# A change to a kernel

A Trainium2 kernel in raw Bass. Each change is traced through the code before it is run; then its result is given, and at the end why.

## The inputs

From the reference program:

~~~python
kernel_name = 'mk_gnn_preln_d2_gnn_r8_14eea4'
~~~

The reference program's inputs, by name, type and shape:

~~~text
x: float32 [12500, 32]
src: int32 [400000]
dst: int32 [400000]
edge_attr_32: float32 [400000, 32]
edge_attr_4: float32 [400000, 4]
edge_weight: float32 [400000]
L1_gnn_W1: float32 [32, 64]
L1_gnn_b1: float32 [64]
L1_gnn_W2: float32 [64, 256]
L1_gnn_b2: float32 [256]
L1_gnn_si_w0: float32 [8, 8]
L1_gnn_si_w1: float32 [8, 8]
~~~

## The kernel

This version passes the check below. Parts that the changes do not touch are left out, as marked.

~~~python
from contextlib import ExitStack
import concourse.bass as bass
from concourse import mybir
P = 128
G = 5
SUP = G * P
HALF = SUP // 2
WIN = 32
R0 = 6
R1 = 6
MUL = 8
D = 4 * MUL
HID = 64
BLK = MUL * MUL
WN = 4 * BLK
PC = 5 * MUL
C110 = 3 ** -0.5
PEG = 3
GB = 8
GT = G - 1
JG = 4
# ... lines 22 to 24 left out
I32 = mybir.dt.int32
ALU = mybir.AluOpType
ACT = mybir.ActivationFunctionType
AX = mybir.AxisListType.X
def largest_divisor(n, most):
    return max(k for k in range(1, most + 1) if n % k == 0)
def gnn_two_layers(nc, x, src_t, src_pe, dst_flat, dst_t, ew_t, sh_t, ft, w1_2, b1_2, w2_2, si_mat, iota,
                   rows, ident, stacked, b2_2, marks, out):
    N = x.shape[0]
    S = src_t.shape[0]
    T = S * G
    NP = largest_divisor(N, 125)
    J = N // NP
    GR = J // JG
    GU = largest_divisor(GR, 5)
    CH = GR // GU
    SPP = largest_divisor(S, 125)
    SK = S // SPP
    NWIN = -(-N // WIN)
    AW = NWIN * WIN + WIN
    NC = -(-N // (GB * P))
# ... lines 46 to 51 stand in the diff
        return b + (r - k) // ring, (r - k) % ring
    with ExitStack() as ctx:
        def sb(name, shape, dt=F32):
            return ctx.enter_context(nc.sbuf_tensor(name, shape, dt))
        def psum(name, shape):
            return ctx.enter_context(nc.psum_tensor(name, shape, F32))
        def sem(name):
            return ctx.enter_context(nc.semaphore(name))
        def sems(name, ring):
            return [sem(f"{name}{r}") for r in range(ring)]
        h0_dram = nc.dram_tensor("h0_table", [N, D], F32).ap()
        h1_dram = nc.dram_tensor("h1_table", [N, D], F32).ap()
        base_dram = nc.dram_tensor("base_table", [S], I32).ap()
        key_dram = nc.dram_tensor("key_table", [S, 1, P], F32).ap()
        span_dram = nc.dram_tensor("span_table", [S], I32).ap()
        w_ps = psum("w_ps", [P, 2, 3, 512])
        hp_ps = psum("hp_ps", [P, 512])
# ... lines 69 to 74 left out
        fold_ps = w_ps[:].rearrange("p q k n -> p (q k) n")
        total0_ps = [fold_ps[0:D, PEG + q, 0:WIN] for q in range(2)]
        hidden_ps = [w_ps[:, q, 2, 0:HALF] for q in range(2)]
        iota_ps, rows_ps = hp_ps[:, 0:WIN], hp_ps[:, WIN:WIN + GB]
        acc = sb("acc", [D, AW])
        x_sb = sb("x_sb", [NP, J * D])
        big = sb("big", [P, max(J * D, KD)])
# ... lines 82 to 91 stand in the diff
        base_bc = sb("base_bc", [P, S], I32)
        least, most = sb("least", [SPP, SK]), sb("most", [SPP, SK])
        least_i, span_i = sb("least_i", [SPP, SK], I32), sb("span_i", [SPP, SK], I32)
        iota_sb = sb("iota_sb", [P, WIN])
        rows_sb = sb("rows_sb", [P, GB])
# ... lines 97 to 108 left out
        idx = sb("idx", [P, R0, G], I32)
# ... lines 110 to 122 left out
        parts = stage_flat[:, 0:3 * KD // 2].bitcast(BF16).rearrange("p (t c b d) -> p t c b d", t=3, c=NC, b=GB)
        flat_parts = parts.rearrange("p t c b d -> p t (c b d)")
        table = big[:, 0:KD]
        table_halves = [slice(0, KD // 2), slice(KD // 2, KD)]
        pick = [prod[:, t].rearrange("p g i c -> p (g i c)")[:, 0:GB * P // 2].bitcast(BF16).rearrange(
            "p (b e) -> p b e", b=GB) for t in range(PEG)]
# ... lines 129 to 134 stand in the diff
            sem(n) for n in ("x_in", "dst_in", "dstt_in", "const_in", "part_in"))
        key_cut, key_out, consts_ready = sem("key_cut"), sem("key_out"), sem("consts_ready")
        reduced, table_ready, tab_out, tab_in, rel_ready = (
            sem(n) for n in ("reduced", "table_ready", "tab_out", "tab_in", "rel_ready"))
        cleared, ones_set = sem("cleared"), sem("ones_set")
        w2_scaled, bias_step, bias_ready = sem("w2_scaled"), sem("bias_step"), sem("bias_ready")
        norm_step, var_step, var_ready, std_ready, h_ready, h_out = (
            sem(n) for n in ("norm_step", "var_step", "var_ready", "std_ready", "h_ready", "h_out"))
        act_staged, pool_staged, folded, added = ([sem(f"{n}{layer}") for layer in (0, 1)] for n in (
            "act_staged", "pool_staged", "folded", "added"))
        res_out = sem("res_out")
        si_scaled, feat_staged, turned, turned_copied, si_done, si_added = (
            sem(n) for n in ("si_scaled", "feat_staged", "turned", "turned_copied", "si_done", "si_added"))
        idx0_in, z0_in, ew_in = (sems(n, R0) for n in ("idx0_in", "z0_in", "ew_in"))
        msg0_ready, sum0_ready, acc0_done = sem("msg0_ready"), sem("sum0_ready"), sem("acc0_done")
        keys_in = [sem(f"keys_in{r}") for r in range(PEG)]
        table_padded, table_in, split_act, split_dve = (
# ... lines 152 to 165 stand in the diff
                for r in range(ring):
                    body(b, r, None)
            for s in range(full * ring, S + lag):
                body(s // ring, s % ring, s)
        def groups(eng, body):
            for k in range(GU):
                body(k, k, True, 0)
            if GR > GU:
                with eng.Fori(1, GR // GU) as g:
                    for k in range(GU):
                        body(g * GU + k, k, False, g)
        assert JG * D == P and G == 5 and 4 * WN == 1024
        def stage_columns(op, n, k, js, staged):
            for j in js:
                col = acc[:, 0:N].rearrange("r (p j) -> r j p", p=NP)[:, bass.ds(n * JG + j, 1), :]
                last = op(stage[j * D:(j + 1) * D, k:k + 1], col)
            last.then_inc(staged, 1)
        span_ready = sem("span_ready")
        wide_free, wide_in, wide_z = ([sem(f"{n}{layer}") for layer in (0, 1)] for n in ("wide_free", "wide_in", "wide_z"))
        wide_step, wide_hot, wide_sum = ([sem(f"{n}{layer}") for layer in (0, 1)] for n in ("wide_step", "wide_hot", "wide_sum"))
        wide_added = [sem("wide_added0"), sem("wide_added1")]
        wide_partial, wide_reduced = sem("wide_partial"), sem("wide_reduced")
        def if_wide(eng):
            eng.wait_ge(span_ready, 1)
            return eng.If(eng.value_load(span_max[0:1, 0:1], min_val=0, max_val=N - 1) >= WIN)
        block = ctx.enter_context(nc.Block())
        @block.sync
# ... lines 193 to 199 stand in the diff
                           (w2_sb, w2_2), (si_raw, si_mat), (b2_sb, b2_2), (marks_sb, marks)):
                sp.dma_start(to[:], of).then_inc(const_in, 16)
            def store_features(turn, dram):
                for c in range(CH):
                    sp.wait_ge(h_ready, turn * CH + c + 1)
                    cols = slice(c * J // CH * D, (c + 1) * J // CH * D)
                    sp.dma_start(dram.rearrange("(p j) d -> p (j d)", p=NP)[:, cols], big[0:NP, cols]).then_inc(h_out, 16)
# ... lines 207 to 224 stand in the diff
                sp.dma_start(base_dram.rearrange("(p k) -> p k", p=SPP), least_i[:]).then_inc(tab_out, 16)
                sp.dma_start(span_dram.rearrange("(p k) -> p k", p=SPP), span_i[:]).then_inc(tab_out, 16)
                load_piece(2)
                sp.wait_ge(tab_out, 32)
                sp.dma_start(base_row[:], base_dram.rearrange("(a s) -> a s", a=1)).then_inc(tab_in, 16)
                sp.dma_start(span_row[:], span_dram.rearrange("(a s) -> a s", a=1)).then_inc(tab_in, 16)
                sp.dma_start(base_bc[:], base_dram.rearrange("(a s) -> a s", a=1).to_broadcast([P, S])
                             ).then_inc(tab_in, 16)
                load_piece(3)
            def load_keys(n, r, s):
                if s is None or s >= PEG:
                    sp.wait_ge(pick_ready, n - PEG + 1)
                    sp.nop(nofuse=True)
                sp.dma_start(key[:, r % PEG, :], key_dram[n].to_broadcast([P, P])).then_inc(keys_in[r % PEG], 16)
            def load0(b, r, s):
                n = b * R0 + r
                if s is None or s >= R0:
                    sp.wait_ge(z0_in[r], b * 16 * GT)
                    sp.nop(nofuse=True)
                    sp.wait_ge(msg0_ready, n - R0 + 1)
                    sp.nop(nofuse=True)
                sp.dma_start(idx[:, r, :], src_t[n]).then_inc(idx0_in[r], 16)
# ... lines 247 to 256 left out
            def wide_loads(layer, loads):
                with if_wide(sp):
                    with sp.Fori(0, S) as n:
                        sp.wait_ge(wide_free[layer], n + 1)
                        for to, of in loads:
                            sp.dma_start(to, of[n]).then_inc(wide_in[layer], 16)
                    sp.wait_ge(wide_free[layer], S + 1)
            wide_loads(0, [(idx[:, 0, :], src_t), (ew_sb[:, 0, :], ew_t)])
            store_features(1, h1_dram)
            def load1(b, r, s):
                n = b * R1 + r
# ... lines 268 to 274 stand in the diff
                sp.dma_start(ft_sb[:, r, :], ft[n]).then_inc(ft_in[r], 16)
# ... lines 276 to 292 stand in the diff
                    if s is None or s >= ring:
# ... lines 294 to 300 stand in the diff
                return gather
            pool.wait_ge(ones_set, 2)
# ... lines 303 to 309 stand in the diff
                        pool.wait_ge(wide_in[layer], (n + 1) * 16 * loads)
                        pool.nop(nofuse=True)
                        for u in range(G):
                            pool.indirect_dma_start(
                                z[:, 0, u, :], None, rows,
                                bass.IndirectOffsetOnAxis(ap=idx[:, 0, u:u + 1], axis=0)).then_inc(wide_z[layer], 16)
            wide_gathers(0, h0_dram, 2)
            def pool_stages(layer):
                pool.wait_ge((acc0_done, acc1_done)[layer], S)
                with if_wide(pool):
                    pool.wait_ge(wide_free[layer], S + 1)
                def stage_share(n, k, first, g):
                    if not first:
                        pool.wait_ge(folded[layer], n - GU + 1)
                        pool.nop(nofuse=True)
                    stage_columns(pool.tensor_copy, n, k, (3,), pool_staged[layer])
# ... lines 326 to 335 stand in the diff
        def _(act):
            act.wait_ge(var_ready, 1)
            nc.scalar.activation(st_std[:], st_eps[:], ACT.Sqrt).then_inc(std_ready, 1)
            act.wait_ge(const_in, 16 * 10)
            nc.scalar.activation(si_sb[:], si_raw[:], ACT.Copy, scale=MUL ** -0.5).then_inc(si_scaled, 1)
            for t, n in ((w2_sb, MUL), (b2_sb, 2 * MUL)):
                cols = t[:].rearrange("p (i c) -> p i c", i=n)[:, :, 0:MUL]
                nc.scalar.activation(cols, cols, ACT.Copy, scale=C110).then_inc(w2_scaled, 1)
            nc.scalar.activation(iota_ps, iota_sb[:], ACT.Copy).then_inc(consts_ready, 1)
            nc.scalar.activation(rows_ps, rows_sb[:], ACT.Copy).then_inc(consts_ready, 1)
            act.wait_ge(table_in, 16 * (4 + (N % P > 0)))
            for t in range(2):
                for h, half in enumerate(table_halves):
                    if t > 0:
                        act.wait_ge(split_dve, h + 1)
                    nc.scalar.activation(flat_parts[:, t, half], table[:, half], ACT.Copy).then_inc(split_act, 1)
            def weigh(b, r, s):
                n = b * R0 + r
                act.wait_ge(ew_in[r], (b + 1) * 16)
                act.wait_ge(z0_in[r], (b + 1) * 16 * GT)
                for u in range(G):
                    if u == GT:
                        act.wait_ge(selected, n + 1)
                    last = nc.scalar.activation(z[:, r, u, :], z[:, r, u, :], ACT.Copy, scale=ew_sb[:, r, u:u + 1])
                last.then_inc(msg0_ready, 1)
# ... lines 361 to 364 left out
            def act_stages(staged, folded):
                def stage_share(n, k, first, g):
                    if not first:
                        act.wait_ge(folded, n - GU + 1)
# ... lines 369 to 374 left out
            def stage_feat(n, k, first, g):
                if k == 0:
                    act.wait_ge(h_ready, g + CH + 1)
                    if not first:
                        act.nop(nofuse=True)
                if not first:
                    act.wait_ge(turned, n - GU + 1)
                    act.nop(nofuse=True)
                nc.scalar.activation(feat[0:NP, k], big[0:NP, bass.ds(n * JG * D, JG * D)], ACT.Copy
                                     ).then_inc(feat_staged, 1)
            def copy_turned(n, k):
                act.wait_ge(turned, n + 1)
                nc.scalar.activation(stage[:, k], fold_ps[:, k, 0:NP], ACT.Copy
                                     ).then_inc(turned_copied, 1)
            def si_copies(n, k, first, g):
                stage_feat(n, k, first, g)
                if not first or k >= 1:
                    copy_turned(n - 1, (k - 1) % GU)
            groups(act, si_copies)
# ... lines 394 to 401 stand in the diff
            def relu(b, r, s):
                n = b * R1 + r
                if s is None or s < S:
                    if s == 0:
                        act.wait_ge(ones_set, 2)
                    act.wait_ge(hidpre_ready, n + 1)
                    if s is None or s >= 2:
# ... lines 409 to 412 left out
                bv, v = before(b, r, R1, 1)
                if s is None or s >= 2:
                    act.wait_ge(hot1_ready, n - 1)
                for u in range(G):
# ... lines 417 to 430 stand in the diff
                    act.wait_ge(hidpre_ready, n + S + 1)
                    act.nop(nofuse=True)
                    relu_hidden(0).then_inc(hid_ready, 1)
                    act.wait_ge(wide_z[1], (n + 1) * 16 * G)
                    act.nop(nofuse=True)
                    act.wait_ge(wide_in[1], (n + 1) * 48)
                    act.nop(nofuse=True)
# ... lines 438 to 441 left out
        def _(pe):
            def sum0(b, r, s):
# ... lines 444 to 447 left out
                if s is None or s < S:
                    pe.wait_ge(pick_ready, n + 1)
                    if s is None or s >= PEG:
                        pe.wait_ge(selected, n - PEG + 1)
                    for blk in range(GB):
                        for t in range(3):
                            mm = pe.matmul(fold_ps[:, k, 0:NC * D], pick[k][:, blk, :], parts[:, t, :, blk, :],
                                           start=(blk == 0 and t == 0), stop=(blk == GB - 1 and t == 2))
                    mm.then_inc(picked, 1)
                if s is None or s >= 4:
# ... lines 458 to 461 left out
                    for u in range(G):
                        mm = pe.matmul(total0_ps[v % 2], z[:, v, u, :], onehot[:, v, u, :],
# ... lines 464 to 474 left out
            def wide_sums0(turn):
                for u in range(G):
                    mm = pe.matmul(total0_ps[0], z[:, 0, u, :], onehot[:, 0, u, :],
# ... lines 478 to 510 left out
            def weights(q):
                for k, cols in enumerate((2 * WN, 2 * WN, WN)):
                    rows = slice(32 * k, 32 * k + 3)
                    pe.matmul(w_ps[:, q, k, 0:cols], ones_sb[rows, :], b2_rows[rows, 0:cols], start=True, stop=False)
                for j in range(2):
                    for k in range(2):
                        half = slice(k * HID, (k + 1) * HID)
                        pe.matmul(w_ps[:, q, k, j * WN:(j + 1) * WN], hid[half, q, j * P:(j + 1) * P], w2_sb[half, :],
                                  start=False, stop=(j == 1))
                for k in range(2):
                    half = slice(k * HID, (k + 1) * HID)
                    mm = pe.matmul(w_ps[half, q, 2, 0:WN], hid[half, q, 2 * P:HALF], w2_sb[half, :], start=False, stop=True)
                return mm
            def window_sums(r, v):
                quarter = MUL * PC // 4
                def columns(u):
                    return prod[:, v, u].rearrange("p i c -> p (i c)")
# ... lines 528 to 534 left out
                for k in range(4):
                    cols = slice(k * quarter, (k + 1) * quarter)
                    mm = pe.matmul(sums_ps[part(k), cols], onehot[:, r, G - 1, :], columns(G - 1)[:, cols],
# ... lines 538 to 542 left out
            def edge_layer(b, r, s):
                n = b * R1 + r
                q = r % 2
                if s == 0:
                    pe.wait_ge(si_added, GR)
                    pe.wait_ge(bias_ready, 1)
                if s is None or 2 <= s <= S + 1:
                    pe.wait_ge(wts_used, n - 1)
                elif s >= S + 2:
                    pe.wait_ge(acc1_done, n - 5)
# ... lines 553 to 558 stand in the diff
                    pe.wait_ge(hot1_ready, n - 2)
                    if s is None or s >= 4:
                        pe.wait_ge(sum1_reduced, n - 3)
                    window_sums(v, v % 3).then_inc(sum1_ready, 1)
                if s is None or s < S:
                    pe.wait_ge(hid_ready, n + 1)
                if s is None or s >= 4:
                    pe.wait_ge(sum1_reduced, n - 3)
                    total = fold_sums(q, q)
                if s is None or s < S:
# ... lines 569 to 575 stand in the diff
                hidden(0, 0).then_inc(hidpre_ready, 1)
                pe.wait_ge(hid_ready, n + S + 1)
                pe.nop(nofuse=True)
                weights(0).then_inc(wts_ready, 1)
            def wide_sums1(turn):
                window_sums(0, 0).then_inc(wide_partial, 1)
                pe.wait_ge(wide_reduced, turn + 1)
                pe.nop(nofuse=True)
                return fold_sums(0, 0)
            wide_sums(1, wide_weights, wide_sums1)
            folds(1)
        @block.vector
# ... lines 588 to 605 stand in the diff
                nc.vector.tensor_tensor(columns(squares), columns(big), columns(big), ALU.mult).then_inc(norm_step, 1)
            def normalise(turn, step):
                dve.wait_ge(norm_step, step)
                nc.vector.tensor_reduce(st_var[:], view(squares), AX, ALU.add).then_inc(var_step, 1)
                dve.wait_ge(var_step, turn * 2 + 1)
                nc.vector.tensor_scalar(st_eps[:], st_var[:], 1.0 / D, EPS, ALU.mult, ALU.add).then_inc(var_ready, 1)
# ... lines 612 to 614 left out
                for c in range(CH):
                    cols = slice(c * J // CH, (c + 1) * J // CH)
                    nc.vector.scalar_tensor_tensor(
                        view(big)[:, cols], view(big)[:, cols], 0.0,
                        st_inv[:, cols].unsqueeze(2).to_broadcast([NP, J // CH, D]),
                        ALU.max, ALU.mult).then_inc(h_ready, 1)
            dve.wait_ge(part_in, 16)
# ... lines 622 to 631 stand in the diff
            nc.vector.tensor_copy(least_i[:], least[:]).then_inc(table_ready, 1)
            nc.vector.tensor_tensor(span_i[:], most[:], least[:], ALU.subtract).then_inc(table_ready, 1)
            dve.wait_ge(dstt_in, 16)
            dve.wait_ge(tab_in, 48)
            nc.vector.tensor_tensor(rel_sb[:].rearrange("p (s g) -> p s g", g=G),
                                    rel_sb[:].bitcast(I32).rearrange("p (s g) -> p s g", g=G),
                                    base_bc[:].unsqueeze(2).to_broadcast([P, S, G]),
                                    ALU.subtract).then_inc(rel_ready, 1)
            nc.vector.tensor_reduce(span_max[:], span_row[:], AX, ALU.max).then_inc(span_ready, 1)
            dve.wait_ge(rel_ready, 1)
            dve.wait_ge(const_in, 16 * 10)
            for t in range(2):
                for h, half in enumerate(table_halves):
                    dve.wait_ge(split_act, t * 2 + h + 1)
                    rest = flat_parts[:, 2, half] if t else table[:, half]
# ... lines 647 to 649 left out
            first, second = b2_rest[:, 0], b2_rest[:, 1]
            nc.vector.tensor_copy(b2_rows[:], b2_sb[:]).then_inc(bias_step, 1)
            dve.wait_ge(bias_step, 1)
            nc.vector.tensor_tensor(first, b2_sb[:], b2_rows[:], ALU.subtract).then_inc(bias_step, 1)
            dve.wait_ge(bias_step, 2)
            nc.vector.tensor_copy(b2_rows[:], first).then_inc(bias_step, 1)
# ... lines 656 to 671 left out
            def take_sums(n, s, base, done, total_ps):
                if s is None or s >= 1:
                    dve.wait_ge(done, n)
                at = acc[:, bass.ds(base, WIN)]
# ... lines 676 to 684 left out
            def select_group(n, b, r):
                k = r % PEG
                done = n * 3
# ... lines 688 to 701 left out
            def layer0(b, r, s):
# ... lines 703 to 707 left out
                if s is None or 3 <= s <= S + 2:
                    bv, v = before(b, r, R0, 3)
# ... lines 710 to 718 left out
            def wide_supertiles(layer, before, last_add, total_ps, between=lambda turn: None):
                free, stepped, hot, summed = wide_free[layer], wide_step[layer], wide_hot[layer], wide_sum[layer]
                added = wide_added[layer]
                with if_wide(dve):
# ... lines 723 to 725 left out
                    with dve.Fori(0, S) as n:
# ... lines 727 to 732 left out
                        nc.vector.tensor_tensor(wide_dst[:], rel, base_bc[:, bass.ds(n, 1)].to_broadcast([P, G]),
                                                ALU.add).then_inc(stepped, 1)
                        dve.wait_ge(stepped, n * 3 + 2)
                        nc.vector.tensor_tensor(wide_dst[:], wide_dst[:], wide_near[:], ALU.add).then_inc(stepped, 1)
                        dve.wait_ge(stepped, n * 3 + 3)
                        dve.nop(nofuse=True)
                        with dve.Fori(0, NWIN) as w:
                            turn = n * NWIN + w
                            nc.vector.tensor_tensor(
                                onehot[:, 0], iota_sb[:].unsqueeze(1).to_broadcast([P, G, WIN]),
                                wide_dst[:].unsqueeze(2).to_broadcast([P, G, WIN]), ALU.is_equal).then_inc(hot, 1)
# ... lines 744 to 746 left out
                            nc.vector.tensor_scalar(wide_dst[:], wide_dst[:], float(-WIN), None, ALU.add
                                                    ).then_inc(added, 1)
                            at = acc[:, bass.ds(w * WIN, WIN)]
                            nc.vector.tensor_tensor(at, at, total_ps, ALU.add).then_inc(added, 1)
                            dve.wait_ge(added, turn * 2 + 2)
                            dve.nop(nofuse=True)
                        dve.engine_nop().then_inc(free, 1)
            def wide_messages0(n):
                dve.wait_ge(wide_in[0], (n + 1) * 32)
# ... lines 756 to 776 stand in the diff
            def reduce_sums(k):
                nc.vector.tensor_reduce(reduced_sb[:, k, :, 0],
                                        sums_i[:, :, 0:2 * MUL].rearrange("p i (b o) -> p o i b", b=2),
                                        mybir.AxisListType.XY, ALU.add)
# ... lines 781 to 787 stand in the diff
                cf = coef[:, q].rearrange("p g i c -> p (g i) c")
                pr = prod[:, v].rearrange("p g i c -> p (g i) c")
                z_g = z[:, r].rearrange("p g (i c) -> p g i c", c=4)
                z_s = z[:, r].rearrange("p g (i c) -> p (g i) c", c=4)[:, :, 0:1]
                sh1 = sh_sb[:, r, :, 1:4]
                nc.vector.tensor_tensor(vsh[:], z_g[:, :, :, 1:4], sh1.unsqueeze(2).to_broadcast([P, G, MUL, 3]),
                                        ALU.mult).then_inc(prod_step, 1)
                step(1)
                nc.vector.tensor_reduce(cf[:, :, 0], vsh[:].rearrange("p g i m -> p (g i) m"), AX, ALU.add
                                        ).then_inc(prod_step, 1)
                dve.wait_ge(wts_ready, ready)
                nc.vector.tensor_tensor(p011[:].rearrange("p g i o -> p (g i) o"), wts[:, :, 2 * MUL:3 * MUL],
                                        z_s.to_broadcast([P, G * MUL, MUL]), ALU.mult).then_inc(prod_step, 1)
                take()
                dve.wait_ge(coef_ready, n + 1)
                nc.vector.tensor_tensor(pr[:, :, 2 * MUL:PC].rearrange("p e (m o) -> p e m o", m=3),
                                        wts[:, :, 3 * MUL:4 * MUL].unsqueeze(2).to_broadcast([P, G * MUL, 3, MUL]),
                                        cf[:, :, 2:5].unsqueeze(3).to_broadcast([P, G * MUL, 3, MUL]), ALU.mult)
                step(2)
                nc.vector.tensor_tensor(pr[:, :, 0:2 * MUL].rearrange("p e (b o) -> p e b o", b=2),
# ... lines 808 to 813 stand in the diff
                reduce()
                step(4)
# ... lines 816 to 826 stand in the diff
                        take_sums(n - 4, None if s is None else s - 4, base, acc1_done, total1_ps[q])
                def reduce():
# ... lines 829 to 852 stand in the diff
    from concourse.bass_utils import run_bass_kernel_spmd
    a = {k: np.ascontiguousarray(v) for k, v in inputs.items()}
    N, E = a["x"].shape[0], a["src"].shape[0]
    S = E // SUP
    assert S * SUP == E
# ... lines 858 to 900 left out
~~~

## The check

Each version is built for the chip and then run in the instruction-level simulator with its race detector on. The run must end, and the outputs must be finite and agree with the reference within bounds. A version can fail by a data race, a semaphore race, a deadlock, NaN or inf, wrong values, a read of memory that it has not written, or a refusal by the build. The simulator fills memory that was never written with NaN and refuses most reads of bytes that still belong to an earlier tile. The race detector takes semaphore waits and drains, with what follows from them, as order. Queue order serves between TensorE's matmuls and transposes, except in the row-tile case below; on another engine it does not order a compute instruction's write after an earlier compute instruction's read, whatever the distance. It also counts as data races, when nothing orders them, two engines on one PSUM bank and 32-partition quadrant, reads included; two matmuls from different row tiles of one tiling mode into one bank and quadrant; and two Pool instructions in which different Q7 cores both read or both write the same 16 partitions, the cores being counted from each operand's start partition. A wait on an engine's compute instruction covers its earlier compute instructions. Most reads of SBUF or PSUM bytes last written under another tensor's name are refused, padding included.

## Change 1, to the kernel above

~~~diff
--- before.py
+++ after.py
@@ -46,6 +46,12 @@
     KD = NC * GB * D
     assert NC * D <= 512
     assert J % JG == 0 and S // R0 >= 2 and GU >= 2
+    def on_pe(r):
+        return r % 2 == 0
+    def nth(b, r, k=0):
+        return (b - 1) * (R1 // 2) + (r + k) // 2
+    def arrivals(b, r):
+        return 16 * (G + b * (GT if on_pe(r) else G))
     def uses(r):
         return S // R0 + (1 if r < S % R0 else 0)
     def before(b, r, ring, k):
@@ -82,10 +88,10 @@
         st_sum, st_neg, st_var = (sb(n, [NP, J]) for n in ("st_sum", "st_neg", "st_var"))
         st_eps, st_std, st_inv = (sb(n, [NP, J]) for n in ("st_eps", "st_std", "st_inv"))
         stage_flat = sb("stage", [P, max(GU * NP, 3 * KD // 2)])
-        squares = sb("squares", [NP, J * D])
+        squares = sb("squares", [P, J * D])
         stage = stage_flat[:, 0:GU * NP].rearrange("p (k n) -> p k n", k=GU)
         feat = sb("feat", [P, max(GU, PEG), JG * D])
-        dst_sb = sb("dst_sb", [SPP, SK * SUP], I32)
+        dst_sb = sb("dst_sb", [P, SK * SUP], I32)
         rel_sb = sb("rel_sb", [P, T])
         base_row, span_row = sb("base_row", [1, S], I32), sb("span_row", [1, S], I32)
         span_max = sb("span_max", [1, 1], I32)
@@ -129,6 +135,11 @@
         group_prod = prod[:, 0].rearrange("p g i c -> p (g i c)")[:, GB * P // 2:GB * P // 2 + NC * D].rearrange(
             "p (c d) -> p c d", d=D)
         key = feat
+        picked_ps = hp_ps[:, 0:NC * D]
+        pick1 = [squares[:, t * GB * P // 2:(t + 1) * GB * P // 2].bitcast(BF16).rearrange("p (b e) -> p b e", b=GB)
+                 for t in range(PEG)]
+        key1 = dst_sb[:, 0:PEG * P].bitcast(F32).rearrange("p (t e) -> p t e", t=PEG)
+        group1_id, group1_hot = sb("group1_id", [P, 1], I32), sb("group1_hot", [P, NC], I32)
         key_part, key_low = sb("key_part", [SPP, SK * P], I32), sb("key_low", [SPP, SK * P])
         group_id, group_hot = sb("group_id", [P, 1], I32), sb("group_hot", [P, NC])
         x_in, dst_in, dstt_in, const_in, part_in = (
@@ -152,14 +163,18 @@
             sem(n) for n in ("table_padded", "table_in", "split_act", "split_dve"))
         pick_ready, picked, group_step, selected = (
             sem(n) for n in ("pick_ready", "picked", "group_step", "selected"))
+        keys1_in = [sem(f"keys1_in{t}") for t in range(PEG)]
+        table1_in, split1_act, split1_dve = sem("table1_in"), sem("split1_act"), sem("split1_dve")
+        pick1_ready, picked1, group1_step, selected1 = (
+            sem(n) for n in ("pick1_ready", "picked1", "group1_step", "selected1"))
         idx1_in, z1_in, sh_in, ft_in = (sems(n, R1) for n in ("idx1_in", "z1_in", "sh_in", "ft_in"))
         hidpre_ready, hid_ready, wts_ready, wts_used = (
             sem(n) for n in ("hidpre_ready", "hid_ready", "wts_ready", "wts_used"))
         coef_ready, hot1_ready, near_ready = (sem(n) for n in ("coef_ready", "hot1_ready", "near_ready"))
         prod_step, msg1_ready, sum1_ready, sum1_reduced, acc1_done = (
             sem(n) for n in ("prod_step", "msg1_ready", "sum1_ready", "sum1_reduced", "acc1_done"))
-        def supertiles(eng, ring, body, lag=0):
-            full = S // ring
+        def supertiles(eng, ring, body, lag=0, written_out=0):
+            full = S // ring - written_out
             for s in range(ring):
                 body(0, s, s)
             with eng.Fori(1, full) as b:
@@ -193,7 +208,7 @@
         def _(sp):
             sp.dma_start(x_sb[:], x.rearrange("(p j) d -> p (j d)", p=NP)).then_inc(x_in, 16)
             sp.dma_start(key_part[:], src_pe.rearrange("(p k) e -> p (k e)", p=SPP)).then_inc(part_in, 16)
-            sp.dma_start(dst_sb[:],
+            sp.dma_start(dst_sb[0:SPP],
                          dst_flat.rearrange("(p e) -> p e", p=SPP)).then_inc(dst_in, 16)
             sp.dma_start(rel_sb[:].bitcast(I32), dst_t).then_inc(dstt_in, 16)
             for to, of in ((iota_sb, iota), (rows_sb, rows), (id_sb, ident), (stacked_sb, stacked), (w1_sb, w1_2), (b1_sb, b1_2),
@@ -207,18 +222,21 @@
             sp.wait_ge(key_cut, 2)
             sp.dma_start(key_dram.rearrange("(p k) a e -> p (k a e)", p=SPP), key_low[:]).then_inc(key_out, 16)
             store_features(0, h0_dram)
+            def load_blocks(rows, first, last):
+                return sp.dma_start(table[:, first * D:last * D].rearrange("a (k d) -> a k d", d=D),
+                                    rows[first * P:last * P].rearrange("(k a) d -> a k d", a=P))
+            def load_last_block(rows):
+                whole = N // P
+                return sp.dma_start(table[0:N - whole * P, whole * D:(whole + 1) * D], rows[whole * P:N])
             def load_tables():
                 whole = N // P
                 cuts = [q * whole // 4 for q in range(5)]
                 def load_piece(q):
-                    sp.dma_start(table[:, cuts[q] * D:cuts[q + 1] * D].rearrange("a (k d) -> a k d", d=D),
-                                 h0_dram[cuts[q] * P:cuts[q + 1] * P].rearrange("(k a) d -> a k d", a=P)
-                                 ).then_inc(table_in, 16)
+                    load_blocks(h0_dram, cuts[q], cuts[q + 1]).then_inc(table_in, 16)
                 sp.wait_ge(h_out, 16 * CH)
                 sp.wait_ge(table_padded, 1)
                 if whole * P < N:
-                    sp.dma_start(table[0:N - whole * P, whole * D:(whole + 1) * D], h0_dram[whole * P:N]
-                                 ).then_inc(table_in, 16)
+                    load_last_block(h0_dram).then_inc(table_in, 16)
                 load_piece(0)
                 load_piece(1)
                 sp.wait_ge(table_ready, 2)
@@ -268,7 +286,9 @@
                 if s is not None and s < R1:
                     sp.wait_ge(z0_in[r], uses(r) * 16 * GT)
                 else:
-                    sp.wait_ge(z1_in[r], b * 16 * G)
+                    sp.wait_ge(z1_in[r], arrivals(b - 1, r))
+                    if on_pe(r) and (s is None or s >= 2 * R1):
+                        sp.wait_ge(selected1, nth(b, r) - R1 // 2 + 1)
                 sp.dma_start(idx[:, r, :], src_t[n]).then_inc(idx1_in[r], 16)
                 if s is None or s >= R1:
                     sp.wait_ge(hidpre_ready, n - R1 + 1)
@@ -276,17 +296,31 @@
                 if s is None or s >= R1:
                     sp.wait_ge(msg1_ready, n - R1 + 1)
                 sp.dma_start(sh_sb[:, r].rearrange("p g c -> p (g c)"), sh_t[n]).then_inc(sh_in[r], 16)
-            supertiles(sp, R1, load1)
+                if s == R1 - 1:
+                    sp.wait_ge(feat_staged, GR)
+                    sp.wait_ge(h_out, 32 * CH)
+                    load_blocks(h1_dram, 0, N // P).then_inc(table1_in, 16)
+                    if N % P:
+                        load_last_block(h1_dram).then_inc(table1_in, 16)
+                    for k in range(PEG):
+                        sp.dma_start(key1[:, k, :], key_dram[R1 + 2 * k].to_broadcast([P, P])).then_inc(keys1_in[k], 16)
+                if on_pe(r) and (s is None or R1 <= s < S - R1):
+                    sp.wait_ge(pick1_ready, nth(b, r) + 1)
+                    sp.nop(nofuse=True)
+                    sp.dma_start(key1[:, r // 2, :], key_dram[n + R1].to_broadcast([P, P])).then_inc(keys1_in[r // 2], 16)
+            supertiles(sp, R1, load1, written_out=1)
             wide_loads(1, [(idx[:, 0, :], src_t), (ft_sb[:, 0, :], ft), (sh_sb[:, 0].rearrange("p g c -> p (g c)"), sh_t)])
-            sp.wait_ge(added[1], GR)
-            sp.dma_start(out.rearrange("(p j) d -> p (j d)", p=NP), x_sb[:]).then_inc(res_out, 16)
-            sp.wait_ge(res_out, 16)
+            for c in range(CH):
+                cols = slice(c * GU * JG * D, (c + 1) * GU * JG * D)
+                sp.wait_ge(added[1], (c + 1) * GU)
+                sp.dma_start(out.rearrange("(p j) d -> p (j d)", p=NP)[:, cols], x_sb[:, cols]).then_inc(res_out, 16)
+            sp.wait_ge(res_out, 16 * CH)
         @block.gpsimd
         def _(pool):
             pool.memset(acc[:], 0.0).then_inc(cleared, 1)
             pool.memset(one_sb[:], 1.0).then_inc(ones_set, 1)
             pool.memset(ones_sb[:], 1.0).then_inc(ones_set, 1)
-            def gathers(ring, rows, idx_in, z_in, used, tiles):
+            def gathers(ring, rows, idx_in, z_in, used, tiles_of):
                 def gather(b, r, s):
                     n = b * ring + r
                     pool.wait_ge(idx_in[r], (b + 1) * 16)
@@ -294,7 +328,7 @@
                         pool.nop(nofuse=True)
                         pool.wait_ge(used, n - ring + 1)
                     pool.nop(nofuse=True)
-                    for u in range(tiles):
+                    for u in range(tiles_of(r, s)):
                         pool.indirect_dma_start(
                             z[:, r, u, :], None, rows,
                             bass.IndirectOffsetOnAxis(ap=idx[:, r, u:u + 1], axis=0)).then_inc(z_in[r], 16)
@@ -303,7 +337,7 @@
             pool.nop(nofuse=True)
             pool.wait_ge(h_out, 16 * CH)
             pool.memset(table[:, N // P * D:KD], 0.0).then_inc(table_padded, 1)
-            supertiles(pool, R0, gathers(R0, h0_dram, idx0_in, z0_in, sum0_ready, GT))
+            supertiles(pool, R0, gathers(R0, h0_dram, idx0_in, z0_in, sum0_ready, lambda r, s: GT))
             def wide_gathers(layer, rows, loads):
                 with if_wide(pool):
                     with pool.Fori(0, S) as n:
@@ -326,10 +360,11 @@
                 groups(pool, stage_share)
             pool_stages(0)
             pool.wait_ge(folded[0], GR)
-            pool.memset(acc[:], 0.0).then_inc(cleared, 1)
             pool.wait_ge(h_out, 32 * CH)
             pool.nop(nofuse=True)
-            supertiles(pool, R1, gathers(R1, h1_dram, idx1_in, z1_in, msg1_ready, G))
+            def tiles1(r, s):
+                return GT if on_pe(r) and (s is None or s >= R1) else G
+            supertiles(pool, R1, gathers(R1, h1_dram, idx1_in, z1_in, msg1_ready, tiles1), written_out=1)
             wide_gathers(1, h1_dram, 3)
             pool_stages(1)
         @block.scalar
@@ -394,8 +429,10 @@
             copy_turned(GR - 1, GU - 1)
             def relu_hidden(q):
                 return nc.scalar.activation(hid[:, q], hidden_ps[q], ACT.Relu, bias=b1_sb[:])
-            def scale_rows(n, r, q):
+            def scale_rows(n, r, q, before_last=lambda: None):
                 for u in range(G):
+                    if u == GT:
+                        before_last()
                     last = nc.scalar.activation(coef[:, q, u, :, 1:5], z[:, r, u, :].rearrange("p (i c) -> p i c", c=4),
                                                 ACT.Copy, scale=sh_sb[:, r, u, 0:1])
                 last.then_inc(coef_ready, 1)
@@ -417,14 +454,24 @@
                     last = nc.scalar.activation(near[:, u, :], iota_sb[:], ACT.Abs, scale=-1.0,
                                                 bias=rel_sb[:, bass.ds((n - 1) * G + u, 1)])
                 last.then_inc(near_ready, 1)
-                act.wait_ge(z1_in[v], (bv + 1) * 16 * G)
+                act.wait_ge(z1_in[v], arrivals(bv, v))
                 act.wait_ge(sh_in[v], (bv + 1) * 16)
                 if s is None or s >= 3:
                     act.wait_ge(wts_used, n - 2)
-                scale_rows(n - 1, v, v % 2)
+                def row_selected():
+                    if on_pe(v) and (s is None or s > R1):
+                        act.wait_ge(selected1, nth(bv, v) + 1)
+                scale_rows(n - 1, v, v % 2, row_selected)
                 act.wait_ge(near_ready, n)
                 nc.scalar.activation(onehot[:, v], near[:], ACT.Relu, scale=-1.0, bias=one_sb[:]).then_inc(hot1_ready, 1)
-            supertiles(act, R1, relu, lag=1)
+                if s == 1:
+                    act.wait_ge(table1_in, 16 * (1 + (N % P > 0)))
+                if s in (1, 2):
+                    for h, half in enumerate(table_halves):
+                        if s == 2:
+                            act.wait_ge(split1_dve, h + 1)
+                        nc.scalar.activation(flat_parts[:, s - 1, half], table[:, half], ACT.Copy).then_inc(split1_act, 1)
+            supertiles(act, R1, relu, lag=1, written_out=1)
             act.wait_ge(acc1_done, S)
             with if_wide(act):
                 with act.Fori(0, S) as n:
@@ -553,6 +600,22 @@
                 if s is None or s < S:
                     pe.wait_ge(ft_in[r], (b + 1) * 16)
                     hidden(r, q).then_inc(hidpre_ready, 1)
+                ahead = 2 if on_pe(r) else 3
+                if s is None or R1 <= s + ahead < S:
+                    i, t = nth(b, r, ahead), (r + ahead) // 2 % PEG
+                    blocks = range(GB // 2, GB) if on_pe(r) else range(GB // 2)
+                    if s == 3:
+                        pe.wait_ge(split1_dve, 4)
+                    if not on_pe(r):
+                        pe.wait_ge(pick1_ready, i + 1)
+                        if s is None or s > 3:
+                            pe.wait_ge(selected1, i)
+                    for blk in blocks:
+                        for p in range(3):
+                            mm = pe.matmul(picked_ps, pick1[t][:, blk, :], parts[:, p, :, blk, :],
+                                           start=(blk == 0 and p == 0), stop=(blk == GB - 1 and p == 2))
+                    if on_pe(r):
+                        mm.then_inc(picked1, 1)
                 if s is None or 3 <= s <= S + 2:
                     v = (r - 3) % R1
                     pe.wait_ge(msg1_ready, n - 2)
@@ -569,7 +632,7 @@
                     weights(q).then_inc(wts_ready, 1)
                 else:
                     total.then_inc(wts_ready, 1)
-            supertiles(pe, R1, edge_layer, lag=4)
+            supertiles(pe, R1, edge_layer, lag=4, written_out=1)
             def wide_weights(n):
                 pe.wait_ge(wide_in[1], (n + 1) * 48)
                 pe.nop(nofuse=True)
@@ -588,18 +651,18 @@
         def _(dve):
             def view(t):
                 return t[0:NP, 0:J * D].rearrange("p (j d) -> p j d", d=D)
-            def centre(first, count, step, ready, at):
+            def centre(of, first, count, step, ready, at):
                 def columns(t):
                     return view(t)[:, bass.ds(first, count), :]
                 def column_stats(t):
                     return t[:, bass.ds(first, count)]
                 dve.wait_ge(ready, at)
-                nc.vector.tensor_reduce(column_stats(st_sum), columns(x_sb), AX, ALU.add).then_inc(norm_step, 1)
+                nc.vector.tensor_reduce(column_stats(st_sum), columns(of), AX, ALU.add).then_inc(norm_step, 1)
                 dve.wait_ge(norm_step, step + 1)
                 nc.vector.tensor_scalar(column_stats(st_neg), column_stats(st_sum), -1.0 / D, None, ALU.mult
                                         ).then_inc(norm_step, 1)
                 dve.wait_ge(norm_step, step + 2)
-                nc.vector.tensor_tensor(columns(big), columns(x_sb),
+                nc.vector.tensor_tensor(columns(big), columns(of),
                                         column_stats(st_neg).unsqueeze(2).to_broadcast([NP, count, D]),
                                         ALU.add).then_inc(norm_step, 1)
                 dve.wait_ge(norm_step, step + 3)
@@ -622,10 +685,10 @@
             nc.vector.tensor_scalar(key_part[:], key_part[:], GB * P - 1, None, ALU.bitwise_and).then_inc(key_cut, 1)
             dve.wait_ge(key_cut, 1)
             nc.vector.tensor_copy(key_low[:], key_part[:]).then_inc(key_cut, 1)
-            centre(0, J, 0, x_in, 16)
+            centre(x_sb, 0, J, 0, x_in, 16)
             normalise(0, 4)
             dve.wait_ge(dst_in, 16)
-            dst_s = dst_sb[:].rearrange("p (k e) -> p k e", k=SK)
+            dst_s = dst_sb[0:SPP].rearrange("p (k e) -> p k e", k=SK)
             nc.vector.tensor_reduce(least[:], dst_s, AX, ALU.min).then_inc(reduced, 1)
             nc.vector.tensor_reduce(most[:], dst_s, AX, ALU.max).then_inc(reduced, 1)
             dve.wait_ge(reduced, 2)
@@ -756,21 +819,21 @@
                 nc.vector.tensor_tensor(z[:, 0], z[:, 0], ew_sb[:, 0].unsqueeze(2).to_broadcast([P, G, D]),
                                         ALU.mult)
             wide_supertiles(0, wide_messages0, acc0_done, total0_ps[0])
-            def group_columns(n):
-                return x_sb[:, bass.ds(n * JG * D, JG * D)]
-            def add_folded(layer, n, k):
+            def group_columns(t, n):
+                return t[0:NP, bass.ds(n * JG * D, JG * D)]
+            def add_folded(layer, to, n, k):
                 dve.wait_ge(folded[layer], n + 1)
-                nc.vector.tensor_tensor(group_columns(n), group_columns(n), fold_ps[0:NP, k, 0:JG * D],
+                nc.vector.tensor_tensor(group_columns(to, n), group_columns(x_sb, n), fold_ps[0:NP, k, 0:JG * D],
                                         ALU.add).then_inc(added[layer], 1)
             def add0(n, k, first, g):
-                add_folded(0, n, k)
+                add_folded(0, squares, n, k)
                 if k == GU - 1:
-                    centre(g * (GU * JG), GU * JG, g * 4 + 4, added[0], n + 1)
+                    centre(squares, g * (GU * JG), GU * JG, g * 4 + 4, added[0], n + 1)
             groups(dve, add0)
             normalise(1, 4 * (1 + CH))
             def add_si(n, k, first, g):
                 dve.wait_ge(si_done, n + 1)
-                nc.vector.tensor_tensor(group_columns(n), group_columns(n), fold_ps[0:NP, k, P:P + JG * D],
+                nc.vector.tensor_tensor(group_columns(x_sb, n), group_columns(x_sb, n), fold_ps[0:NP, k, P:P + JG * D],
                                         ALU.add).then_inc(si_added, 1)
             groups(dve, add_si)
             STEPS = 4
@@ -781,7 +844,7 @@
                 return nc.vector.tensor_reduce(reduced_sb[:, k, :, 1:4].rearrange("p o m -> p m o"),
                                                sums_i[:, :, 2 * MUL:PC].rearrange("p i (m o) -> p m o i", m=3),
                                                AX, ALU.add)
-            def products(n, r, q, v, ready, take, reduce):
+            def products(n, r, q, v, ready, take, gathered, reduce):
                 def step(i):
                     dve.wait_ge(prod_step, n * STEPS + i)
                 wts = w_ps[:, q].rearrange("p k n -> p (k n)")[:, 0:G * WN].rearrange("p (e c) -> p e c", c=4 * MUL)
@@ -808,6 +871,7 @@
                                         wts[:, :, 0:2 * MUL].rearrange("p e (b o) -> p e b o", b=2),
                                         cf[:, :, 0:2].unsqueeze(3).to_broadcast([P, G * MUL, 2, MUL]), ALU.mult
                                         ).then_inc(wts_used, 1)
+                gathered()
                 step(3)
                 nc.vector.tensor_reduce(t011[:], p011[:].rearrange("p g i o -> p g o i"), AX, ALU.add
                                         ).then_inc(prod_step, 1)
@@ -816,11 +880,31 @@
                 nc.vector.tensor_tensor(tail[:, v].rearrange("p g (m o) -> p g m o", m=3),
                                         t011[:].unsqueeze(2).to_broadcast([P, G, 3, MUL]),
                                         sh1.unsqueeze(3).to_broadcast([P, G, 3, MUL]), ALU.mult).then_inc(msg1_ready, 1)
+            def make_pick1(b, r, s):
+                t = r // 2
+                dve.wait_ge(keys1_in[t], (b + 1) * 16)
+                if s is None or s >= R1:
+                    dve.wait_ge(picked1, nth(b, r) + 1)
+                nc.vector.tensor_tensor(pick1[t], rows_sb[:].unsqueeze(2).to_broadcast([P, GB, P]),
+                                        key1[:, t].unsqueeze(1).to_broadcast([P, GB, P]), ALU.is_equal
+                                        ).then_inc(pick1_ready, 1)
+            def select_group1(b, r):
+                i, v, done = nth(b, r, 3), (r + 3) % R1, nth(b, r, 3) * 2
+                dve.wait_ge(idx1_in[v], (b + (r + 3) // R1 + 1) * 16)
+                nc.vector.tensor_scalar(group1_id[:], idx[:, v, GT:G], (GB * P).bit_length() - 1, None,
+                                        ALU.logical_shift_right).then_inc(group1_step, 1)
+                dve.wait_ge(group1_step, done + 1)
+                nc.vector.tensor_tensor(group1_hot[:], iota_sb[:, 0:NC], group1_id[:].to_broadcast([P, NC]),
+                                        ALU.is_equal).then_inc(group1_step, 1)
+                dve.wait_ge(picked1, i + 1)
+                dve.wait_ge(group1_step, done + 2)
+                by_group = picked_ps.rearrange("p (c d) -> p c d", d=D)
+                nc.vector.copy_predicated(z[:, v, GT, :].unsqueeze(1).to_broadcast([P, NC, D]),
+                                          group1_hot[:].unsqueeze(2).to_broadcast([P, NC, D]), by_group
+                                          ).then_inc(selected1, 1)
             def layer1(b, r, s):
                 n = b * R1 + r
                 q = r % 2
-                if s == 4:
-                    dve.wait_ge(cleared, 2)
                 base = first_column(n - 4) if s is None or s >= 4 else None
                 def take():
                     if base is not None:
@@ -829,24 +913,37 @@
                     if s is None or 2 <= s <= S + 1:
                         dve.wait_ge(sum1_ready, n - 1)
                         reduce_sums(q).then_inc(sum1_reduced, 1)
+                def gathered():
+                    if on_pe(r) and (s is None or s < S - R1):
+                        make_pick1(b, r, s)
+                    if not on_pe(r) and (s is None or R1 <= s + 3 < S):
+                        select_group1(b, r)
+                if s in (2, 3):
+                    for h, half in enumerate(table_halves):
+                        dve.wait_ge(split1_act, (s - 2) * 2 + h + 1)
+                        rest = flat_parts[:, 2, half] if s == 3 else table[:, half]
+                        nc.vector.tensor_tensor(rest, table[:, half], flat_parts[:, s - 2, half], ALU.subtract
+                                                ).then_inc(split1_dve, 1)
                 if s is None or s < S:
-                    dve.wait_ge(z1_in[r], (b + 1) * 16 * G)
+                    dve.wait_ge(z1_in[r], arrivals(b, r))
+                    if on_pe(r) and (s is None or s >= R1):
+                        dve.wait_ge(selected1, nth(b, r) + 1)
                     dve.wait_ge(sh_in[r], (b + 1) * 16)
-                    products(n, r, q, r % 3, n + 1, take, reduce)
+                    products(n, r, q, r % 3, n + 1, take, gathered, reduce)
                 else:
                     dve.wait_ge(wts_ready, n + 1)
                     take()
                     reduce()
-            supertiles(dve, R1, layer1, lag=4)
+            supertiles(dve, R1, layer1, lag=4, written_out=1)
             def wide_messages1(n):
                 dve.wait_ge(wide_in[1], (n + 1) * 48)
-                products(n + S, 0, 0, 0, n + S + 5, lambda: None, lambda: None)
+                products(n + S, 0, 0, 0, n + S + 5, lambda: None, lambda: None, lambda: None)
             def wide_reduce(turn):
                 dve.wait_ge(wide_partial, turn + 1)
                 dve.nop(nofuse=True)
                 reduce_sums(0).then_inc(wide_reduced, 1)
             wide_supertiles(1, wide_messages1, acc1_done, total1_ps[0], wide_reduce)
-            groups(dve, lambda n, k, first, g: add_folded(1, n, k))
+            groups(dve, lambda n, k, first, g: add_folded(1, x_sb, n, k))
 def kernel(**inputs):
     import numpy as np
     import concourse.bacc as bacc
~~~

### Trace

1. Hunks in order.
- Helpers `on_pe`, `nth`, `arrivals`.
- `squares` and `dst_sb` grow to P partitions, with unchanged bytes per partition.
- New views: `picked_ps` on `hp_ps`, `pick1` on `squares`, `key1` on `dst_sb`. New small tensors `group1_id`, `group1_hot`.
- New semaphores `keys1_in`, `table1_in`, `split1_act`, `split1_dve`, `pick1_ready`, `picked1`, `group1_step`, `selected1`. `supertiles` gains `written_out`.
- SP: block loaders, a second load of `table` from `h1_dram`, key loads, output stored in CH parts.
- Pool: the second `acc` memset goes; even ring slots gather GT tiles after the first ring.
- ACT: new wait counts, and splits of `table` at s = 1 and 2.
- PE: a pick block between `hidden` and `window_sums`.
- DVE: `centre` takes a source, `add0` writes `squares`; `make_pick1`, `select_group1`, and splits at s = 2 and 3.

2. Removed memset. Does layer 1 add onto stale sums? `acc` now carries layer 0's sums into layer 1. `add_folded(0, squares, n, k)` writes x plus fold into `squares`, so `x_sb` no longer holds layer 0's addend. At the end `add_folded(1, x_sb, n, k)` adds the fold of both layers. The total is the same: x + si + fold0 + fold1. For ordering, DVE waits `folded[0]` up to GR in `add0` before any layer 1 write to `acc`, and the folds follow the staging. The `cleared` wait for 2 leaves with its increment.

3. `centre(squares, ...)`. It reads `squares`, writes `big`, and waits `step + 3` before `big*big` goes back into the same `squares` columns. Both earlier reads are complete by that wait. The variance read of `normalise(0)` is covered by its wait on `var_step`.

4. Reused bytes. `key1` overwrites `dst_sb`, whose reads ended before `reduced` reached 2. SP waited `table_ready` 2, which follows. `table` is overwritten after `feat_staged` GR and `h_out` 32*CH, so ACT's reads and SP's stores of `big` are done. `pick1` is written by DVE after its own variance read of `squares` has been waited for. `parts` overwrites `stage`. ACT's wait on `hidpre_ready` follows PE's `pe.wait_ge(si_added, GR)`, and `si_added` follows `si_done`. The padding rows of `table` hold finite older features or zeros and are never the selected row of a valid edge.

5. Gather counts. `arrivals(b, r)` = 16*(5 + 4b) for even r: 80, 144, 208. Pool issues 5 tiles at b = 0 and 4 afterwards. For odd r it is 80, 160, 240. SP waits `arrivals(b - 1, r)`, which is 80 at b = 1. The counts agree.

6. Split handshake between ACT and DVE. ACT s = 1 waits `table1_in`, which SP issues in its own s = 5. SP's printed first-ring waits (`z0_in`, `feat_staged`, `h_out`) need nothing from layer 1. ACT then raises `split1_act` to 2. DVE at the start of s = 2 waits 1 and 2, subtracts, and raises `split1_dve` to 2. ACT s = 2 waits 1 and 2 and raises `split1_act` to 4. DVE at the start of s = 3 waits 3 and 4 and raises `split1_dve` to 3 and 4. Between these two engines there is no circle. The value 4 therefore belongs to DVE's s = 3, after the whole of DVE's s = 2.

7. PE's pick block. At s = 3, r = 3, which is odd, so `ahead` = 3. The test `R1 <= s + ahead < S` reads 6 <= 6 < S. It is true, because `S // R0 >= 2` gives S >= 12. `nth(0, 3, 3)` = -3 + 3 = 0, t = 0, blocks 0 to 3. Then `if s == 3: pe.wait_ge(split1_dve, 4)`. PE stops here until DVE begins s = 3. `hidden(3, 1)` has already been issued above it.

8. Can DVE get to s = 3 while PE stands there? DVE's s = 2 runs `products(2, ...)`.
- It needs `wts_ready` 3, from PE's s = 2, which is behind PE.
- It needs `coef_ready` 3, from ACT's s = 3. There `hidpre_ready` 4 comes from the `hidden` just issued, and `wts_used` 1 comes from DVE's s = 0.
- After `step(3)` and the `t011` reduction it calls `reduce()`, whose body is `if s is None or 2 <= s <= S + 1: dve.wait_ge(sum1_ready, n - 1)`. With n = 2 that is a wait for `sum1_ready` >= 1.

9. Who raises `sum1_ready` first? The printed increment is `window_sums(v, v % 3).then_inc(sum1_ready, 1)`, under `if s is None or 3 <= s <= S + 2`. Its first trip is PE's s = 3, with v = 0. In the new body this stands below the pick block. So PE at s = 3 must pass `split1_dve` 4 before it raises `sum1_ready` to 1.

10. The circle: PE s = 3 waits for `split1_dve` 4; DVE raises that at the start of s = 3; DVE s = 2 waits inside `reduce()` for `sum1_ready` 1; PE raises that after its wait. Could another path raise either semaphore? `split1_dve` is incremented only in the `s in (2, 3)` block, and no wide path touches it. The wide layer's sums raise `wide_partial`, not `sum1_ready`, and come later anyway. Could PE run `window_sums` ahead of its wait? The Trainium skill has TensorE pull only LDWEIGHTS ahead, with matmuls in program order. Each engine has one instruction stream, so the wait holds what follows. In the code before the change, PE s = 3 needed only `ft_in[3]` from SP, and `wts_used` 2, `msg1_ready` 1 and `hot1_ready`, all from earlier DVE and ACT trips, so the pairing of DVE's s = 2 with PE's s = 3 was safe. The new wait closes the circle on every schedule.

11. Remaining places, briefly. `copy_predicated` takes one PSUM input, `picked_ps`, beside an SBUF integer mask, which keeps the rule of one PSUM tensor input. `picked_ps` begins with `start` at the first block of each pick, and PE waits `selected1` before the next pick. In a middle trip the odd-r pick needs `pick1_ready` i + 1, from a DVE trip three back, so no circle arises there. The output stores wait `added[1]` in steps of GU, and GR = CH*GU.

12. Weighing: buffer reuse, counts and sums close. The one fault is the wait at PE s = 3 against DVE s = 2, certain and independent of data. Before that point no unordered access shows in the printed lines; the left-out lines do not bear on the four lines of the circle. The run is expected to stop in layer 1's first ring, with PE, DVE and then the rest waiting.

Verdict before the run: it deadlocks (chance of passing: 3 in 100).

### Result

The version was refused by the build.

~~~text
AssertionError: CopyPredicated output 0 (z): the access pattern [[960, 128], [0, 13], [1, 32]] ([step, count] pairs, steps in elements) names some elements more than once. No semaphore wait can go between two writes of one instruction, and bass does not define which of them stays (an accumulating DMA loses additions). Name each element once, or split the instruction into several, each waiting for the one before to complete.
  line 932, in layer1: products(n, r, q, r % 3, n + 1, take, gathered, reduce)
  line 874, in products: gathered()
  line 920, in gathered: select_group1(b, r)
  line 902, in select_group1: nc.vector.copy_predicated(z[:, v, GT, :].unsqueeze(1).to_broadcast([P, NC, D]),
~~~

## Trying a fix

The message rejects the output of `nc.vector.copy_predicated` in `select_group1`. `z[:, v, GT, :]` is broadcast over `NC`, so `[0, 13]` names each of the 32 row elements of `[1, 32]` 13 times. An unset mask suppresses a value, but the access pattern still repeats its destination. The change added this call; no other printed output has that form. A repair can produce all groups at distinct addresses, then write the row once. Masking into `NC * D` = 416 words and reducing over groups does that. `prod` is busy in layer 1, whereas `squares` is free above the 1536 words of `pick1`. Steps 7 to 10 found a second fault that the build never reached: PE at s = 3 waits for `split1_dve` 4 before raising the `sum1_ready` 1 that DVE's s = 2 needs. `window_sums` therefore goes ahead of the pick block.

~~~diff
--- before.py
+++ after.py
@@ -140,5 +140,6 @@
                  for t in range(PEG)]
         key1 = dst_sb[:, 0:PEG * P].bitcast(F32).rearrange("p (t e) -> p t e", t=PEG)
-        group1_id, group1_hot = sb("group1_id", [P, 1], I32), sb("group1_hot", [P, NC], I32)
+        group1_prod = squares[:, PEG * GB * P // 2:PEG * GB * P // 2 + NC * D].rearrange("p (c d) -> p c d", d=D)
+        group1_id, group1_hot = sb("group1_id", [P, 1], I32), sb("group1_hot", [P, NC])
         key_part, key_low = sb("key_part", [SPP, SK * P], I32), sb("key_low", [SPP, SK * P])
         group_id, group_hot = sb("group_id", [P, 1], I32), sb("group_hot", [P, NC])
@@ -601,4 +602,11 @@
                     pe.wait_ge(ft_in[r], (b + 1) * 16)
                     hidden(r, q).then_inc(hidpre_ready, 1)
+                if s is None or 3 <= s <= S + 2:
+                    v = (r - 3) % R1
+                    pe.wait_ge(msg1_ready, n - 2)
+                    pe.wait_ge(hot1_ready, n - 2)
+                    if s is None or s >= 4:
+                        pe.wait_ge(sum1_reduced, n - 3)
+                    window_sums(v, v % 3).then_inc(sum1_ready, 1)
                 ahead = 2 if on_pe(r) else 3
                 if s is None or R1 <= s + ahead < S:
@@ -617,11 +625,4 @@
                     if on_pe(r):
                         mm.then_inc(picked1, 1)
-                if s is None or 3 <= s <= S + 2:
-                    v = (r - 3) % R1
-                    pe.wait_ge(msg1_ready, n - 2)
-                    pe.wait_ge(hot1_ready, n - 2)
-                    if s is None or s >= 4:
-                        pe.wait_ge(sum1_reduced, n - 3)
-                    window_sums(v, v % 3).then_inc(sum1_ready, 1)
                 if s is None or s < S:
                     pe.wait_ge(hid_ready, n + 1)
@@ -890,5 +891,5 @@
                                         ).then_inc(pick1_ready, 1)
             def select_group1(b, r):
-                i, v, done = nth(b, r, 3), (r + 3) % R1, nth(b, r, 3) * 2
+                i, v, done = nth(b, r, 3), (r + 3) % R1, nth(b, r, 3) * 3
                 dve.wait_ge(idx1_in[v], (b + (r + 3) // R1 + 1) * 16)
                 nc.vector.tensor_scalar(group1_id[:], idx[:, v, GT:G], (GB * P).bit_length() - 1, None,
@@ -900,7 +901,9 @@
                 dve.wait_ge(group1_step, done + 2)
                 by_group = picked_ps.rearrange("p (c d) -> p c d", d=D)
-                nc.vector.copy_predicated(z[:, v, GT, :].unsqueeze(1).to_broadcast([P, NC, D]),
-                                          group1_hot[:].unsqueeze(2).to_broadcast([P, NC, D]), by_group
-                                          ).then_inc(selected1, 1)
+                nc.vector.tensor_tensor(group1_prod, by_group, group1_hot[:].unsqueeze(2).to_broadcast([P, NC, D]),
+                                        ALU.mult).then_inc(group1_step, 1)
+                dve.wait_ge(group1_step, done + 3)
+                nc.vector.tensor_reduce(z[:, v, GT, :], group1_prod.rearrange("p c d -> p d c"), AX, ALU.add
+                                        ).then_inc(selected1, 1)
             def layer1(b, r, s):
                 n = b * R1 + r
~~~

The product names 416 distinct scratch words and the reduction writes 32 row elements once. With `NC` = 13 and `NP` at most 125, `squares` holds at least 3168 words, above the 1952 needed. Three increments match `done = 3 * i`; `step(4)` orders reuse of the scratch. At s = 3 `sum1_ready` now precedes the PE wait, and the waits of later window sums need only earlier DVE and ACT trips. Non-finite padding or another use of `hp_ps` in the left-out lines remains the main risk. Chance of passing: 66 in 100.

The patched version stopped with an error in the simulator.

~~~text
ValueError: sem-ge-reg wait on semaphore #180 (selected1) compares with register SP_tmp_349 = -2, which the hardware reads as unsigned 4294967294. A wait value must be between 0 and 2147483647.
~~~

### A second try, on top of the first

The first fault is gone: the build accepts the new selection. Another fault now shows, in SP's middle trips. `load1` waits for `selected1` at `nth(b, r) - R1 // 2 + 1`. The first middle trip has b = 1 and r = 0, so `nth` gives 0 and the value is 0 - 3 + 1 = -2, the number in the message; r = 2 gives -1. The guard `s >= 2 * R1` protects only written-out trips, since `s is None` also holds at b = 1. The repair must keep the old `idx` slot until `select_group1` has read it. `msg1_ready` at `n - R1 + 1` does this: DVE raises it in trip n - 6, after that tile's selection in trip n - 9, and it is at least 1. The change's other printed counts are non-negative from b = 1.

~~~diff
--- before.py
+++ after.py
@@ -290,5 +290,5 @@
                     sp.wait_ge(z1_in[r], arrivals(b - 1, r))
                     if on_pe(r) and (s is None or s >= 2 * R1):
-                        sp.wait_ge(selected1, nth(b, r) - R1 // 2 + 1)
+                        sp.wait_ge(msg1_ready, n - R1 + 1)
                 sp.dma_start(idx[:, r, :], src_t[n]).then_inc(idx1_in[r], 16)
                 if s is None or s >= R1:
~~~

Every middle trip has n >= 6, so the compared value starts at 1. A wait on DVE's later increment covers its earlier selection. SP already waits for this value before its `sh_sb` load; DVE needs the new index only in trip n - 3, after trip n - 6, so no circle arises. A further hidden fault in the left-out lines, or in a PSUM or padding value, remains possible. Chance of passing: 70 in 100.

The patched version passed the check.

The run confirms the three repairs together in the simulator; the patched version was not run on a chip, and no hunk was tested alone. The patch cures the faults. It also adds some order that the faults did not require: every pick block now stands behind the waits of `window_sums`, though only s = 3 needed that, and even slots' index loads wait for a tile's whole products. "after that tile's selection in trip n - 9" holds from n = 12; earlier slots had no selection.

## Why change 1 failed

The deciding rule, that one instruction's output may name each element only once, comes from the message; the builder judges the pattern without looking at mask values. The Trainium skill's DMA page states a similar rule for DMA destinations. Before the change `select_group1` did not exist, and layer 1 gathered all `G` tiles of each slot.

The second run adds a rule of its own: a wait value held in a register must stay within the range that the message gives, because the hardware reads it as unsigned. A wait meant to hold trivially in early trips cannot be written as a negative count. Before the change the printed wait there was on `z1_in` at `b * 16 * G`, which is positive from b = 1.

The trace in hindsight. Step 11 went wrong. It closed `copy_predicated` because it "takes one PSUM input, `picked_ps`, beside an SBUF integer mask", so it examined the inputs and never the output. Writing out the pattern of the destination would have raised the question of repeated writes.

Step 5 checked the `z1_in` counts of `load1` at b = 1 but not the `selected1` count of the wait that follows it. Putting b = 1 and r = 0 into it gives the negative value.

Step 12 then said that the one fault was the wait at PE s = 3. That missed a fault which the build meets before any simulation, and the negative count behind it.

The circle of steps 7 to 10 holds on the printed lines. No run tested it, since the first try already moved `window_sums` above the pick block. The patched version does not have it: `sum1_ready` no longer stands behind the wait for `split1_dve`.

To carry over. When a change gives a compute instruction a broadcast view as its output, write out the [step, count] pairs of that output: a step of 0 with a count above 1 names elements repeatedly, and a predicate mask does not excuse it to the builder. When it adds a wait inside a loop, also compute the count for the loop's first trip: a Python guard on `s` does not protect a trip in which `s` is None, and the value must not be negative.
